# Pacing of the layer-weight loads on the sync queue, and the order of the tensor engine's stages in the feed-forward tile pipeline

A Trainium2 kernel in raw Bass, reviewed for correctness before it was run.

## The reference

~~~python
import numpy as np
import jax
import jax.numpy as jnp
def _softmax(x, axis=-1):
    return jax.nn.softmax(x, axis=axis)
def _gelu(x):
    return jax.nn.gelu(x, approximate=True)
def _silu(x):
    return jax.nn.silu(x)
def _sigmoid(x):
    return jax.nn.sigmoid(x)
def _layernorm(x, axis=-1, eps=1e-05):
    m = jnp.mean(x, axis=axis, keepdims=True)
    v = jnp.var(x, axis=axis, keepdims=True)
    return (x - m) / jnp.sqrt(v + eps)
def _scatter_add(tgt, idx, src, axis=0):
    return tgt.at[idx].add(src)
def _segment_sum(src, seg, n):
    return jax.ops.segment_sum(src, seg, n)
kernel_name = 'mk_adj_ffn_d1_adj_r2_748388'
def setup_inputs(seed: int=0):
    np.random.seed(seed)
    _w = jnp.asarray
    def _rec_inputs():
        import jax
        import jax.numpy as jnp
        _gk = jax.random.key(seed)
        x = -0.0001538 + 1 * jax.random.normal(jax.random.fold_in(_gk, 1), (128, 128, 384), jnp.float32)
        _a = jax.random.bernoulli(jax.random.fold_in(_gk, 2), 0.03125, (128, 128, 128))
        _af = _a.astype(jnp.float32)
        adj = _af
        return (x, adj)
    x, adj = _rec_inputs()
    def _L0_gnn_setup():
        import jax, jax.numpy as jnp
        import numpy as np
        LN_EPS = 1e-12
        def _digcn_forward(hidden_state, adjacency_matrix, Wl, bl, Ws, bs, Wr, br, ln_w, ln_b):
            B, S, D = hidden_state.shape
            temper = jnp.asarray(D, jnp.float32) ** 0.5
            i = jnp.arange(S)
            upper = (i[None, :] > i[:, None]).astype(hidden_state.dtype)
            lower = (i[None, :] < i[:, None]).astype(hidden_state.dtype)
            def layer(h, params):
                wl, b_l, ws, b_s, wr, b_r, g, beta = params
                u = jnp.einsum('bid,bjd->bij', h, h) / temper
                a = jax.nn.softmax(u, axis=-1)
                delta = a * adjacency_matrix
                attn = delta / (jnp.sum(delta, axis=-1, keepdims=True) + 1e-10)
                hl = h @ wl.T + b_l
                hs = h @ ws.T + b_s
                hr = h @ wr.T + b_r
                diag_a = jnp.diagonal(attn, axis1=1, axis2=2)
                ctx = jnp.einsum('bij,bjd->bid', attn * upper, hl) + diag_a[..., None] * hs + jnp.einsum('bij,bjd->bid', attn * lower, hr)
                mean = ctx.mean(-1, keepdims=True)
                var = ctx.var(-1, keepdims=True)
                o = (ctx - mean) / jnp.sqrt(var + LN_EPS) * g + beta
                return (jax.nn.relu(o), None)
            out, _ = jax.lax.scan(layer, hidden_state, (Wl, bl, Ws, bs, Wr, br, ln_w, ln_b))
            return out
        key = jax.random.key(seed)
        ks = jax.random.split(key, 6)
        B, S, D, L = (8, 512, 384, 2)
        scale = (1.0 / D) ** 0.5
        hidden_state = jax.random.normal(ks[0], (B, S, D), jnp.float32)
        adjacency_matrix = (jax.random.uniform(ks[1], (B, S, S)) < 0.05).astype(jnp.float32)
        Wl = jax.random.normal(ks[2], (L, D, D), jnp.float32) * scale
        Ws = jax.random.normal(ks[3], (L, D, D), jnp.float32) * scale
        Wr = jax.random.normal(ks[4], (L, D, D), jnp.float32) * scale
        bl = jnp.zeros((L, D), jnp.float32)
        bs = jnp.zeros((L, D), jnp.float32)
        br = jnp.zeros((L, D), jnp.float32)
        ln_w = jnp.ones((L, D), jnp.float32)
        ln_b = jnp.zeros((L, D), jnp.float32)
        return dict(hidden_state=hidden_state, adjacency_matrix=adjacency_matrix, Wl=Wl, bl=bl, Ws=Ws, bs=bs, Wr=Wr, br=br, ln_w=ln_w, ln_b=ln_b)
    _L0_gnn_all = _L0_gnn_setup()
    _L0_gnn_in = {k: v for k, v in _L0_gnn_all.items() if k in ('Wl', 'bl', 'Ws', 'bs', 'Wr', 'br', 'ln_w', 'ln_b')}
    del _L0_gnn_all
    def _L0_ffn_setup():
        import jax, jax.numpy as jnp
        import numpy as np
        H = 384
        R = 64
        E = 8
        B, S = (8, 1024)
        key = jax.random.key(seed)
        ks = jax.random.split(key, 10)
        s_in = 1.0 / np.sqrt(H)
        s_r = 1.0 / np.sqrt(R)
        return {'x': jax.random.normal(ks[0], (B, S, H), dtype=jnp.float32), 'enc_w': jax.random.uniform(ks[1], (H, R), jnp.float32, -s_in, s_in), 'enc_b': jax.random.uniform(ks[2], (R,), jnp.float32, -s_in, s_in), 'sw_w': jax.random.uniform(ks[3], (R, E), jnp.float32, -s_r, s_r), 'sw_b': jax.random.uniform(ks[4], (E,), jnp.float32, -s_r, s_r), 'w1': jax.random.uniform(ks[5], (E, H, R), jnp.float32, -s_in, s_in), 'b1': jax.random.uniform(ks[6], (E, R), jnp.float32, -s_in, s_in), 'w2': jax.random.uniform(ks[7], (E, R, H), jnp.float32, -s_r, s_r), 'b2': jax.random.uniform(ks[8], (E, H), jnp.float32, -s_r, s_r)}
    _L0_ffn_all = _L0_ffn_setup()
    _L0_ffn_in = {k: v for k, v in _L0_ffn_all.items() if k in ('enc_w', 'enc_b', 'sw_w', 'sw_b', 'w1', 'b1', 'w2', 'b2')}
    del _L0_ffn_all
    return {'x': x, 'adj': adj, 'L0_gnn_Wl': _L0_gnn_in['Wl'], 'L0_gnn_bl': _L0_gnn_in['bl'], 'L0_gnn_Ws': _L0_gnn_in['Ws'], 'L0_gnn_bs': _L0_gnn_in['bs'], 'L0_gnn_Wr': _L0_gnn_in['Wr'], 'L0_gnn_br': _L0_gnn_in['br'], 'L0_gnn_ln_w': _L0_gnn_in['ln_w'], 'L0_gnn_ln_b': _L0_gnn_in['ln_b'], 'L0_ffn_enc_w': _L0_ffn_in['enc_w'], 'L0_ffn_enc_b': _L0_ffn_in['enc_b'], 'L0_ffn_sw_w': _L0_ffn_in['sw_w'], 'L0_ffn_sw_b': _L0_ffn_in['sw_b'], 'L0_ffn_w1': _L0_ffn_in['w1'], 'L0_ffn_b1': _L0_ffn_in['b1'], 'L0_ffn_w2': _L0_ffn_in['w2'], 'L0_ffn_b2': _L0_ffn_in['b2']}
def reference(x, adj, L0_gnn_Wl, L0_gnn_bl, L0_gnn_Ws, L0_gnn_bs, L0_gnn_Wr, L0_gnn_br, L0_gnn_ln_w, L0_gnn_ln_b, L0_ffn_enc_w, L0_ffn_enc_b, L0_ffn_sw_w, L0_ffn_sw_b, L0_ffn_w1, L0_ffn_b1, L0_ffn_w2, L0_ffn_b2):
    import jax
    import jax.numpy as jnp
    def _L0_gnn_ref(hidden_state, adjacency_matrix, Wl, bl, Ws, bs, Wr, br, ln_w, ln_b):
        import jax, jax.numpy as jnp
        import numpy as np
        LN_EPS = 1e-12
        def _digcn_forward(hidden_state, adjacency_matrix, Wl, bl, Ws, bs, Wr, br, ln_w, ln_b):
            B, S, D = hidden_state.shape
            temper = jnp.asarray(D, jnp.float32) ** 0.5
            i = jnp.arange(S)
            upper = (i[None, :] > i[:, None]).astype(hidden_state.dtype)
            lower = (i[None, :] < i[:, None]).astype(hidden_state.dtype)
            def layer(h, params):
                wl, b_l, ws, b_s, wr, b_r, g, beta = params
                u = jnp.einsum('bid,bjd->bij', h, h) / temper
                a = jax.nn.softmax(u, axis=-1)
                delta = a * adjacency_matrix
                attn = delta / (jnp.sum(delta, axis=-1, keepdims=True) + 1e-10)
                hl = h @ wl.T + b_l
                hs = h @ ws.T + b_s
                hr = h @ wr.T + b_r
                diag_a = jnp.diagonal(attn, axis1=1, axis2=2)
                ctx = jnp.einsum('bij,bjd->bid', attn * upper, hl) + diag_a[..., None] * hs + jnp.einsum('bij,bjd->bid', attn * lower, hr)
                mean = ctx.mean(-1, keepdims=True)
                var = ctx.var(-1, keepdims=True)
                o = (ctx - mean) / jnp.sqrt(var + LN_EPS) * g + beta
                return (jax.nn.relu(o), None)
            out, _ = jax.lax.scan(layer, hidden_state, (Wl, bl, Ws, bs, Wr, br, ln_w, ln_b))
            return out
        return _digcn_forward(hidden_state, adjacency_matrix, Wl, bl, Ws, bs, Wr, br, ln_w, ln_b)
    def _L0_ffn_ref(x, enc_w, enc_b, sw_w, sw_b, w1, b1, w2, b2):
        import jax, jax.numpy as jnp
        import numpy as np
        H = 384
        R = 64
        E = 8
        B, S = (8, 1024)
        b, s, d = x.shape
        xt = x.reshape(-1, d)
        x_enc = xt @ enc_w + enc_b
        route_prob = jax.nn.softmax(x_enc @ sw_w + sw_b, axis=-1)
        route_prob_max = jnp.max(route_prob, axis=-1)
        routes = jnp.argmax(route_prob, axis=-1)
        onehot = jax.nn.one_hot(routes, E, dtype=xt.dtype)
        h = jnp.einsum('td,edr->ter', xt, w1) + b1[None]
        h = jax.nn.gelu(h, approximate=False)
        h = h * onehot[..., None]
        out = jnp.einsum('ter,erd->td', h, w2) + onehot @ b2
        out = out * route_prob_max[:, None]
        return out.reshape(b, s, d)
    x = x + _L0_gnn_ref(_layernorm(x, axis=-1), adj, L0_gnn_Wl, L0_gnn_bl, L0_gnn_Ws, L0_gnn_bs, L0_gnn_Wr, L0_gnn_br, L0_gnn_ln_w, L0_gnn_ln_b)
    x = x + _L0_ffn_ref(_layernorm(x, axis=-1), L0_ffn_enc_w, L0_ffn_enc_b, L0_ffn_sw_w, L0_ffn_sw_b, L0_ffn_w1, L0_ffn_b1, L0_ffn_w2, L0_ffn_b2)
    return x
_drawn_inputs = setup_inputs
def setup_inputs(seed=0):
    import zlib
    import numpy as np
    out = dict(_drawn_inputs(seed))
    spreads = {'L0_gnn_bl': (0.0, 0.1),
     'L0_gnn_bs': (0.0, 0.415),
     'L0_gnn_br': (0.0, 0.1),
     'L0_gnn_ln_w': (1.0, 0.2),
     'L0_gnn_ln_b': (0.0, 0.1)}
    factors = {'L0_ffn_enc_b': 8.0, 'L0_ffn_sw_b': 3.521, 'L0_ffn_b1': 31.552, 'L0_ffn_b2': 5.045}
    for name, (base, spread) in spreads.items():
        noise = np.random.default_rng([zlib.crc32(name.encode()), seed]).standard_normal(out[name].shape)
        drawn = base * np.exp(spread * noise) if base else spread * noise
        out[name] = jnp.asarray(drawn.astype(out[name].dtype))
    for name, factor in factors.items():
        out[name] = (out[name] * factor).astype(out[name].dtype)
    return out
~~~

## The kernel before

This version passed the check below.

Parts that the change does not touch are left out, as marked.

~~~python
from contextlib import ExitStack
import numpy as np
import concourse.bass as bass
from concourse import mybir
F32 = mybir.dt.float32
F32R = mybir.dt.float32r
I32 = mybir.dt.int32
U32 = mybir.dt.uint32
ALU = mybir.AluOpType
ACT = mybir.ActivationFunctionType
AX_X = mybir.AxisListType.X
P = 128
LN_INPUT_EPS = 1e-5
LN_LAYER_EPS = 1e-12
DENOM_EPS = 1e-10
ADJS = 4
BODY = 8
HIGH, LOW = 64, 96
def build(nc, x, adj, Wl, bl, Ws, bs, Wr, br, ln_w, ln_b,
          enc_w, enc_b, sw_w, sw_b, w1, b1, w2, b2, out):
    B, S, D = x.shape
    L = Wl.shape[0]
    C = D // P
    E, _, R = w1.shape
    TOKENS = B * S
    T = 2
    TILE = T * P
    TILES = TOKENS // TILE + E
    CAP = TOKENS + TILE
    TAIL = E * CAP
    WORDS = D + 4
    SCALE, SHIFT, PROB, ID = D, D + 1, D + 2, D + 3
    BATCH = 4
    RING = 8
    FRONT, ROUNDER = TILE, float(1 << 23)
# ... lines 36 to 38 left out
    with ctx:
        def sb(name, shape, dt=F32, where=ctx):
            return where.enter_context(nc.sbuf_tensor(name, shape, dt))
        def sem(name):
            return ctx.enter_context(nc.semaphore(name))
        def per_layer(name):
            return [sem(f"{name}{l}") for l in range(L)]
        buckets = nc.dram_tensor("buckets", [TAIL + TILE, WORDS], F32, kind="Internal").ap()
        bank = [ctx.enter_context(nc.psum_tensor(f"bank{k}", [P, 512], F32)) for k in range(8)]
# ... lines 48 to 56 left out
        const_in, ffn_in = sem("const_in"), sem("ffn_in")
        wt_in = [sem(f"wt_in{l}") for l in range(L)]
        zeroed, ident_made, ident_r_made = sem("zeroed"), sem("ident_made"), sem("ident_r_made")
        filled, route_consts_made = sem("filled"), sem("route_consts_made")
# ... lines 61 to 71 left out
        with gnn_ctx:
# ... lines 73 to 187 left out
            setup_bank = bank[1]
            SCORES, EXPO, TURNED = slice(0, P), slice(P, 2 * P), slice(0, P)
            TURNED_X1, TURNED_X1_LAST = slice(2 * P, 4 * P), slice(3 * P, 4 * P)
            PART = P // BATCH
            logit_rows_of = hT_bank[0:2 * E, TURNED_X1_LAST]
            logits_of = turned_bank[:, P:P + BATCH * E]
            places_of = score_bank[:, 2 * P + BATCH * E:2 * P + 2 * BATCH * E]
            ends_of = score_bank[:, 2 * P + 2 * BATCH * E:2 * P + 2 * BATCH * E + E]
            rows_of = score_bank[0:1, 2 * P + 3 * BATCH * E:2 * P + 3 * BATCH * E + TILES]
            experts_of = score_bank[0:1, 2 * P + 3 * BATCH * E + TILES:2 * P + 3 * BATCH * E + 2 * TILES]
            twice_of = hT_bank[:, 0:TILES]
            route_parts = setup_bank[:, C * P:C * P + (C + 1) * E]
            weight_banks = (bank[4], bank[5], bank[6])
            LAG = 2
            UNITS = L * B
            LOOP = 4 * RING
            FIRST, LAST = LAG + 1 + 3 * RING, B - 2 - ADJS
            assert (LAST + 1 - FIRST) % LOOP == 0 and RING % ADJS == 0 and FIRST % 2 == 1
            TURN_LAG, LOGIT_LAG, CHOICE_LAG, PLACE_LAG, SCATTER_LAG = LAG + 2, LAG + 3, LAG + 4, LAG + 5, LAG + 6
            def place(s, l):
                if l == 0:
                    return s if isinstance(s, int) and s < LAG else s * 2 - LAG
                return s + B if isinstance(s, int) and s + LAG >= B else s * 2 + (LAG + 1)
            def known(s, l, key):
                return None if isinstance(s, int) and not 0 <= s < B else (s, l, key)
            def around(i, key, half):
                if half == 0:
                    return (known(i, 0, key), known(i - 1 - LAG, 1, key - 1 - LAG) or known(i - 1, 0, key - 1),
                            known(i - LAG, 1, key - LAG) or known(i + 1, 0, key + 1))
                return (known(i - LAG, 1, key - LAG), known(i, 0, key) or known(i - 1 - LAG, 1, key - 1 - LAG),
                        known(i + 1, 0, key + 1) or known(i + 1 - LAG, 1, key + 1 - LAG))
            def second(i, key, half):
                if isinstance(i, int) and i < LAG:
                    return known(i + 1 - LAG, 1, key + 1 - LAG) or known(i + 2, 0, key + 2)
                if half == 0:
                    return known(i + 1, 0, key + 1) or known(i + 1 - LAG, 1, key + 1 - LAG)
                return (known(i + 1 - LAG, 1, key + 1 - LAG) if known(i + 1, 0, key + 1)
                        else known(i + 2 - LAG, 1, key + 2 - LAG))
            def slots(i, key):
                for half in range(2):
                    u, w, v = around(i, key, half)
                    if u or (isinstance(i, int) and i == B + LAG and half == 0):
                        yield half, u, w, v, second(i, key, half) if u else None
                    else:
                        yield half, None, None, None, None
            def number(u, half):
                n = place(u[0], u[1])
                return n, n % 2 if isinstance(n, int) else half
            def later(n):
                return not isinstance(n, int) or n > 0
            def steps(eng, step):
                for i in range(0, FIRST):
                    step(i, i)
                with eng.Fori(0, (LAST + 1 - FIRST) // LOOP) as some:
                    for k in range(LOOP):
                        step(some * LOOP + (FIRST + k), FIRST + k)
                for i in range(LAST + 1, B + SCATTER_LAG):
                    step(i, i)
            def sample(i, key, lag):
                return None if isinstance(i, int) and not 0 <= i - lag < B else (i - lag, (key - lag) % RING)
            def batch_end(i, key, lag):
                s = sample(i, key, lag)
                return s if s and s[1] % BATCH == BATCH - 1 else None
            def leaving(i, key, half):
                for back in range(2):
                    end = batch_end(i, key, SCATTER_LAG + back)
                    if end and isinstance(end[0], int) and end[0] == B - 1:
                        return [(end[0], end[1], end[1] - n) for n in range(BATCH - 1, -1, -1)] if half == back == 0 else []
                    if end:
                        return [(end[0], end[1], end[1] - (BATCH - 1) + 2 * back + half)]
                return []
            def passed(i):
                return min(UNITS, UNITS - (B + LAG - i)) if isinstance(i, int) and i >= B else 0
            def after(s, batches):
                return not isinstance(s, int) or s >= batches * BATCH
            W_STEP, W_COPIES, PAD_STEP = 2, 4, FIRST - 1
            assert W_STEP + 2 * E + 1 <= FIRST
            def w2_turn(i, half):
                n = 2 * (i - W_STEP) + half if isinstance(i, int) else -1
                return divmod(n, W_COPIES) if 0 <= n < W_COPIES * E else None
            def w2_turn_before(i, half):
                n = 2 * (i - W_STEP) + half - W_COPIES if isinstance(i, int) else -1
                return divmod(n, W_COPIES) if 0 <= n < W_COPIES * E and n % W_COPIES < 2 else None
            CONST_LOADS, BIAS_LOADS, FFN_LOADS = 8, 3, C + 5
            with nc.Block() as block:
                @block.sync
                def _(sp):
                    def load_x(s, k):
                        if not isinstance(s, int) or s > 1:
                            sp.wait_ge(h0_ready, s - 1)
                        sp.dma_start(x_in[k][:], x[s, :, :]).then_inc(x_loaded[k], 16)
                    def load_adj(s, k):
                        if not isinstance(s, int) or s >= ADJS:
                            sp.wait_ge(delta_ready, place(s - ADJS, 1) + 1)
                        sp.dma_start(adj_in[k][:], adj[s, :, :]).then_inc(adj_loaded[k], 16)
                    def load_residual(s):
                        if later(s):
                            sp.wait_ge(x1_ready, s)
                        sp.dma_start(x_res[:], x[s, :, :]).then_inc(xres_loaded, 16)
                    def step(i, key):
                        if known(i + 3, 0, key + 3):
                            load_x(i + 3, (key + 3) % 2)
                        if known(i + 1, 0, key + 1):
                            load_adj(i + 1, (key + 1) % ADJS)
                        if known(i - LAG, 1, key):
                            load_residual(i - LAG)
                    load_x(0, 0)
                    load_adj(0, 0)
                    load_x(1, 1)
                    for l in range(L):
                        for m, w in enumerate((Wl, Ws, Wr)):
                            sp.dma_start(stage[:, m, l, :, :],
                                         w[l, :, :].rearrange("(c p) d -> p c d", p=P)).then_inc(wt_in[l], 16)
                    for m, b in enumerate((bl, bs, br)):
                        sp.dma_start(bias_rep[m][:], b.partition_broadcast(P)).then_inc(bias_loaded, 16)
                    sp.dma_start(gamma[:], ln_w.partition_broadcast(P)).then_inc(const_in, 16)
                    sp.dma_start(beta[:], ln_b.partition_broadcast(P)).then_inc(const_in, 16)
                    for half in range(2):
                        sp.dma_start(b1_col[half * R:(half + 1) * R, :], b1.rearrange("e r -> r e"),
                                     allow_slow_non_contiguous=True).then_inc(const_in, 16)
                    load_x(2, 0)
                    def first_steps(i, key):
                        step(i, key)
                        if isinstance(i, int) and i == PAD_STEP:
                            sp.wait_ge(pads_made, 1)
                            for row in [e * CAP for e in range(E)] + [TAIL]:
                                sp.dma_start(buckets[row:row + TILE, :].rearrange("(p t) w -> p t w", t=T), pads[:]
                                             ).then_inc(pads_stored, 16)
                        if isinstance(i, int) and i == 0:
                            sp.wait_ge(wT_done, 3 * L * C)
                            raw_top, raw_bottom = w2_top[:].bitcast(F32), w2_bottom[:].bitcast(F32)
                            by_row = w2.rearrange("e r d -> r e d")
                            for c in range(C):
                                sp.dma_start(w1_all[:, :, c, :], w1[:, c * P:(c + 1) * P, :].rearrange("e p r -> p e r")
                                             ).then_inc(ffn_in, 16)
                            for half in range(2):
                                sp.dma_start(raw_top[half * R:(half + 1) * R, :, :], by_row).then_inc(ffn_in, 16)
                            sp.dma_start(raw_bottom[0:R, :, :], by_row).then_inc(ffn_in, 16)
                            sp.wait_ge(w2_cleared, 1)
                            for row in (HIGH, LOW):
                                sp.dma_start(raw_bottom[row:row + 1, :, :], b2.rearrange("(o e) d -> o e d", o=1)
                                             ).then_inc(ffn_in, 16)
                    steps(sp, first_steps)
                @block.tensor
                def _(pe):
                    def turn_h(v, n):
                        s, l, key = v
                        if l == 0:
                            pe.wait_ge(h0_ready, s + 1)
                        else:
                            pe.wait_ge(tail_done, place(s, 0) + 1)
                        if later(n):
                            pe.wait_ge(hThi_ready, n)
                        rows = h0 if l == 0 else h1[key % 2]
                        for c in range(C):
                            last = pe.transpose(hT_bank[:, c * P:(c + 1) * P], rows[:, c * P:(c + 1) * P], ident[:])
                        last.then_inc(hT_done, 1)
                    def scores(n):
                        pe.wait_ge(hT_ready, n + 1)
                        if later(n):
                            pe.wait_ge(delta_ready, n)
                        for c in range(C):
                            hc = hT[:, c * P:(c + 1) * P]
                            last = pe.matmul(score_bank[:, SCORES], hc, hc, start=(c == 0), stop=(c == C - 1))
                        last.then_inc(scores_done, 1)
                    def project(o, l, m, k):
                        for c in range(C):
                            hi, lo = hT_hi[k][:, c * P:(c + 1) * P], hT_lo[k][:, c * P:(c + 1) * P]
                            w_hi, w_lo = wT_hi[:, l, m, c, :], wT_lo[:, l, m, c, :]
                            pe.matmul(o, hi, w_hi, start=False, stop=False, skip_group_check=True)
                            pe.matmul(o, hi, w_lo, start=False, stop=False, skip_group_check=True)
                            last = pe.matmul(o, lo, w_hi, start=False, stop=(c == C - 1), skip_group_check=True)
                        return last
                    def project_self(u, n, k):
                        pe.wait_ge(hThi_ready, n + 1)
                        pe.wait_ge(hTlo_ready, n + 1)
                        pe.wait_ge(selfseed_ready, n + 1)
                        project(self_bank[:, 0:D], u[1], 1, k).then_inc(self_done, 1)
                    def project_left(u, n, k):
                        pe.wait_ge(leftseed_ready, n + 1)
                        project(left_bank[:, 0:D], u[1], 0, k).then_inc(left_done, 1)
                    def project_right(u, n, k):
                        pe.wait_ge(rightseed_ready, n + 1)
                        project(right_bank[:, 0:D], u[1], 2, k).then_inc(right_done, 1)
                    def turn_delta(n):
                        pe.wait_ge(delta_ready, n + 1)
                        if isinstance(n, int) and n == 1:
                            pe.wait_ge(route_made, 1)
                        if later(n):
                            pe.wait_ge(deltaTlo_ready, n)
                        pe.transpose(turned_bank[:, TURNED], delta[:], ident[:]).then_inc(deltaT_done, 1)
                    def aggregate(n, k):
                        o = ctx_banks[k][:, 0:D]
                        pe.wait_ge(selfterm_ready, n + 1)
                        pe.wait_ge(leftlo_ready, n + 1)
                        up_hi, up_lo = deltaT_hi[:, 0:P], deltaT_lo[:, 0:P]
                        down_hi, down_lo = deltaT_hi[:, P:2 * P], deltaT_lo[:, P:2 * P]
                        pe.wait_ge(uphi_ready, n + 1)
                        pe.matmul(o, up_hi, left_hi[:], start=False, stop=False, skip_group_check=True)
                        pe.matmul(o, up_hi, left_lo[:], start=False, stop=False, skip_group_check=True)
                        pe.wait_ge(rightlo_ready, n + 1)
                        pe.wait_ge(downhi_ready, n + 1)
                        pe.matmul(o, down_hi, right_hi[:], start=False, stop=False, skip_group_check=True)
                        pe.matmul(o, down_hi, right_lo[:], start=False, stop=False, skip_group_check=True)
                        pe.wait_ge(uplo_ready, n + 1)
                        pe.matmul(o, up_lo, left_hi[:], start=False, stop=False, skip_group_check=True)
                        pe.wait_ge(downlo_ready, n + 1)
                        pe.matmul(o, down_lo, right_hi[:], start=False, stop=True, skip_group_check=True
                                  ).then_inc(ctx_done, 1)
                    def turn_x1_first(s, k, n):
                        pe.wait_ge(x1_ready, s + 1)
                        pe.wait_ge(deltaTlo_ready, n)
                        if later(s):
                            pe.wait_ge(x1Tlo_ready, s)
                        for c in range(2):
                            pe.transpose(turned_bank[:, (2 + c) * P:(3 + c) * P], rows[:, k, c * P:(c + 1) * P], ident[:])
                    def turn_x1_last(s, k, n):
                        pe.wait_ge(hThi_ready, n)
                        if later(s):
                            pe.wait_ge(rows_taken, s)
                        pe.transpose(hT_bank[:, TURNED_X1_LAST], rows[:, k, 2 * P:3 * P], ident[:]).then_inc(x1T_done, 1)
# ... lines 409 to 453 left out
                    def turn_weights(l):
                        pe.wait_ge(wt_in[l], 16 * 3)
                        for m in range(3):
                            for dc in range(C):
# ... lines 458 to 1177 left out
                            ("straight", [[1, 1]], FRONT, TILE), ("lower", [[1, E], [-1, E]], 0, 0), ("position", [[1, T]], 0, T)):
                        pool.iota(per_tile[name][:], pattern=pattern, base=base, channel_multiplier=by_partition,
                                  allow_small_or_imprecise_dtypes=True).then_inc(row_consts, 1)
                    pool.wait_ge(row_consts, 6)
                    pool.nop(nofuse=True)
                    pool.tensor_scalar(per_tile["lower"][:], per_tile["lower"][:], 0.0, None, ALU.is_ge
                                       ).then_inc(route_consts_made, 1)
                    steps(pool, step)
        ffn_ctx = ExitStack()
        with ffn_ctx:
            def ring_sb(n, name, shape, dt=F32):
                return [sb(f"{name}{k}", shape, dt, ffn_ctx) for k in range(n)]
            OUT_RING = 4
            tok = ring_sb(RING, "tok", [P, T, WORDS])
            n2_rows = ring_sb(2, "n2_rows", [P, T, D])
            n2T = ring_sb(2, "n2T", [P, C, TILE])
            w1_pick = ring_sb(2, "w1_pick", [P, C, 2, R])
            b1_pick = ring_sb(2, "b1_pick", [P, 1])
            gelu_out = ring_sb(2, "gelu_out", [P, TILE])
            gelu_top = ring_sb(4, "gelu_top", [P, TILE], F32R)
            gelu_bottom = ring_sb(4, "gelu_bottom", [P, TILE], F32R)
            out_rows = ring_sb(OUT_RING, "out_rows", [P, T, D])
            row_ids = ring_sb(RING, "row_ids", [P, T], I32)
            tok_loaded = [sem(f"tok_loaded{k}") for k in range(RING)]
            stored = [sem(f"stored{k}") for k in range(OUT_RING)]
            ids_kept = sem("ids_kept")
            ones_set = sem("ones_set")
            n2_act_ready, n2_dve_ready, turned, first_copied, last_copied = map(sem, (
                "n2_act_ready", "n2_dve_ready", "turned", "first_copied", "last_copied"))
            w1_picked, b1_picked, hidden_done, gelu_ready, gelu_top_ready, gelu_bottom_ready = map(sem, (
                "w1_picked", "b1_picked", "hidden_done", "gelu_ready", "gelu_top_ready", "gelu_bottom_ready"))
            y_done, y_ready = sem("y_done"), sem("y_ready")
            turn_banks = ((bank[0], bank[1]), (bank[2], bank[3]))
            hidden_banks = (bank[4], bank[5])
            y_banks = (bank[6], bank[7])
            OUTPUT, GELUS, DEPTH = 4, 4, 5
            def tiles(eng, step):
                for i in range(RING):
                    step(i, i)
                with eng.Fori(1, TILES // RING) as block_of:
                    for k in range(RING):
                        step(block_of * RING + k, k)
                for i in range(TILES, TILES + DEPTH):
                    step(i, i % RING)
            def there(j):
                return not isinstance(j, int) or 0 <= j < TILES
            def past(j, n):
                return not isinstance(j, int) or j >= n
            with nc.Block() as block:
                @block.sync
                def _(sp):
                    def load(j, k):
                        if past(j, RING):
                            sp.wait_ge(y_ready, T * (j - RING) + T)
                            sp.nop(nofuse=True)
                            sp.wait_ge(ids_kept, j - RING + 1)
                        row = sp.value_load(tile_row[0:1, j:j + 1] if isinstance(j, int) else
                                            tile_row[0:1, bass.ds(j, 1)], min_val=0, max_val=TAIL)
                        sp.dma_start(tok[k][:], buckets[bass.ds(row, TILE), :].rearrange("(p t) w -> p t w", t=T)
                                     ).then_inc(tok_loaded[k], 16)
                    for k in range(RING):
                        sp.wait_ge(scattered[k], 16 * (B // RING))
                    sp.wait_ge(pads_stored, 16 * (E + 1))
                    sp.wait_ge(tiles_ready, 2)
                    for j in range(RING):
                        load(j, j)
                    with sp.Fori(1, TILES // RING) as block_of:
                        for k in range(RING):
                            load(block_of * RING + k, k)
                    for k in range(OUT_RING):
                        sp.wait_ge(stored[k], 16 * T * (TILES // OUT_RING))
                @block.tensor
                def _(pe):
                    def turn(j, k):
                        pe.wait_ge(n2_act_ready, j + 1)
                        pe.wait_ge(n2_dve_ready, j + 1)
                        if past(j, 2):
                            pe.wait_ge(first_copied, j - 1)
                            pe.wait_ge(last_copied, j - 1)
                        first, last_bank = turn_banks[k % 2]
                        for c in range(C):
                            o = first[:, c * TILE:(c + 1) * TILE] if c < 2 else last_bank[:, 0:TILE]
                            for t in range(T):
                                last = pe.transpose(o[:, t * P:(t + 1) * P],
                                                    n2_rows[k % 2][:, t, c * P:(c + 1) * P], ident[:])
                        last.then_inc(turned, 1)
                    def hidden(j, k):
                        pe.wait_ge(w1_picked, j + 1)
                        pe.wait_ge(first_copied, j + 1)
                        pe.wait_ge(last_copied, j + 1)
                        if past(j, 2):
                            pe.wait_ge(gelu_ready, j - 1)
                        o = hidden_banks[k % 2][:, 0:TILE]
                        for c in range(C):
                            last = pe.matmul(o, w1_pick[k % 2][:, c, :, :].rearrange("p h r -> p (h r)"),
                                             n2T[k % 2][:, c, :], start=(c == 0), stop=(c == C - 1))
                        last.then_inc(hidden_done, 1)
                    def output(j, k):
                        e = pe.value_load(tile_expert[0:1, j:j + 1] if isinstance(j, int) else
                                          tile_expert[0:1, bass.ds(j, 1)], min_val=0, max_val=E - 1)
                        pe.wait_ge(gelu_top_ready, j + 1)
                        pe.wait_ge(gelu_bottom_ready, j + 1)
                        for t in range(T):
                            if past(j, 1):
                                pe.wait_ge(y_ready, T * (j - 1) + t + 1)
                            o, rows = y_banks[t][:, 0:D], slice(t * P, (t + 1) * P)
                            pe.matmul(o, gelu_top[k % GELUS][:, rows], w2_top[:, e, :], start=True, stop=False)
                            pe.matmul(o, gelu_bottom[k % GELUS][:, rows], w2_bottom[:, e, :], start=False, stop=True
                                      ).then_inc(y_done, 1)
                    def step(i, k):
                        if there(i - 2):
                            hidden(i - 2, k - 2)
                        if there(i - 1):
                            turn(i - 1, k - 1)
                        if there(i - OUTPUT):
                            output(i - OUTPUT, (k - OUTPUT) % RING)
                    pe.wait_ge(tiles_ready, 2)
                    pe.wait_ge(ones_set, 3 * GELUS)
                    tiles(pe, step)
                @block.scalar
                def _(act):
                    def normalise(j, k):
                        act.wait_ge(tok_loaded[k], 16 // RING * (j - k) + 16)
                        if past(j, 2):
                            act.wait_ge(turned, j - 1)
                        act.activation(n2_rows[k % 2][:, 0, :], tok[k][:, 0, 0:D], ACT.Identity,
                                       bias=tok[k][:, 0, SHIFT:SHIFT + 1], scale=tok[k][:, 0, SCALE:SCALE + 1]
                                       ).then_inc(n2_act_ready, 1)
                    def pick_w1(j, k):
                        e = act.value_load(tile_expert[0:1, j:j + 1] if isinstance(j, int) else
                                           tile_expert[0:1, bass.ds(j, 1)], min_val=0, max_val=E - 1)
                        if past(j, 2):
                            act.wait_ge(hidden_done, j - 1)
                        act.copy(w1_pick[k % 2][:], w1_all[:, e, :, :].unsqueeze(2).broadcast_to([P, C, 2, R])
                                 ).then_inc(w1_picked, 1)
                        if past(j, 2):
                            act.wait_ge(gelu_ready, j - 1)
                        act.copy(b1_pick[k % 2][:], b1_col[:, bass.ds(e, 1)]).then_inc(b1_picked, 1)
                    def copy_first(j, k):
                        act.wait_ge(turned, j + 1)
                        if past(j, 2):
                            act.wait_ge(hidden_done, j - 1)
                        act.copy(n2T[k % 2][:, 0:2, :].rearrange("p c t -> p (c t)"), turn_banks[k % 2][0][:, 0:2 * TILE]
                                 ).then_inc(first_copied, 1)
                    def gelu(j, k):
                        act.wait_ge(hidden_done, j + 1)
                        act.wait_ge(b1_picked, j + 1)
                        if past(j, 2):
                            act.wait_ge(gelu_top_ready, j - 1)
                            act.wait_ge(gelu_bottom_ready, j - 1)
                        act.activation(gelu_out[k % 2][:], hidden_banks[k % 2][:, 0:TILE], ACT.Gelu,
                                       bias=b1_pick[k % 2][:, 0:1]).then_inc(gelu_ready, 1)
                    def step(i, k):
                        if there(i):
                            normalise(i, k)
                        if there(i - 1):
                            pick_w1(i - 1, k - 1)
                            copy_first(i - 1, k - 1)
                        if there(i - 2):
                            gelu(i - 2, k - 2)
                    act.wait_ge(tiles_ready, 2)
                    tiles(act, step)
                @block.vector
                def _(dve):
                    def normalise(j, k):
                        dve.wait_ge(tok_loaded[k], 16 // RING * (j - k) + 16)
                        if past(j, 2):
                            dve.wait_ge(turned, j - 1)
                        dve.tensor_scalar(n2_rows[k % 2][:, 1, :], tok[k][:, 1, 0:D], tok[k][:, 1, SCALE:SCALE + 1],
                                          tok[k][:, 1, SHIFT:SHIFT + 1], ALU.mult, ALU.add).then_inc(n2_dve_ready, 1)
                    def copy_last(j, k):
                        dve.wait_ge(turned, j + 1)
                        if past(j, 2):
                            dve.wait_ge(hidden_done, j - 1)
                        dve.tensor_copy(n2T[k % 2][:, 2, :], turn_banks[k % 2][1][:, 0:TILE]).then_inc(last_copied, 1)
                    def gelu_high(j, k):
                        dve.wait_ge(gelu_ready, j + 1)
                        if past(j, GELUS):
                            dve.wait_ge(y_done, T * (j - GELUS) + T)
                        dve.tensor_copy(gelu_top[k % GELUS][:], gelu_out[k % 2][:]).then_inc(gelu_top_ready, 1)
                    def gelu_low(j, k):
                        dve.wait_ge(gelu_top_ready, j + 1)
                        dve.tensor_tensor(gelu_bottom[k % GELUS][0:R, :], gelu_out[k % 2][0:R, :],
                                          gelu_top[k % GELUS][0:R, :].bitcast(F32), ALU.subtract
                                          ).then_inc(gelu_bottom_ready, 1)
                    def combine(j, k):
                        for t in range(T):
                            dve.wait_ge(y_done, T * j + t + 1)
                            if past(j, OUT_RING) and t == 0:
                                dve.wait_ge(stored[k % OUT_RING], 16 * T // OUT_RING * (j - OUT_RING - k % OUT_RING) + 16 * T)
                            dve.scalar_tensor_tensor(out_rows[k % OUT_RING][:, t, :], y_banks[t][:, 0:D],
                                                     tok[k][:, t, PROB:PROB + 1], tok[k][:, t, 0:D],
                                                     ALU.mult, ALU.add).then_inc(y_ready, 1)
                    def step(i, k):
                        if there(i - DEPTH):
                            combine(i - DEPTH, (k - DEPTH) % RING)
                        if there(i):
                            normalise(i, k)
                        if there(i - 1):
                            copy_last(i - 1, k - 1)
                        if there(i - 2):
                            gelu_high(i - 2, k - 2)
                            gelu_low(i - 2, k - 2)
                    for k in range(GELUS):
                        dve.memset(gelu_bottom[k][HIGH:P, :].bitcast(F32), 0.0).then_inc(ones_set, 1)
                    dve.wait_ge(ones_set, GELUS)
                    for k in range(GELUS):
                        for row in (HIGH, LOW):
                            dve.memset(gelu_bottom[k][row:row + 1, :].bitcast(F32), 1.0).then_inc(ones_set, 1)
                    tiles(dve, step)
                @block.gpsimd
                def _(pool):
                    def keep_ids(j, k):
                        pool.wait_ge(tok_loaded[k], 16 // RING * (j - k) + 16)
                        if past(j, RING):
                            pool.wait_ge(stored[k % OUT_RING], 16 * T // OUT_RING * (j - RING - k % OUT_RING) + 16 * T)
                        pool.nop(nofuse=True)
                        pool.tensor_tensor(row_ids[k][:], tok[k][:, :, ID].bitcast(I32),
                                           again[:, j, :] if isinstance(j, int) else
                                           again[:, bass.ds(j, 1), :].rearrange("p a t -> p (a t)"), ALU.add
                                           ).then_inc(ids_kept, 1)
                    def store(j, k):
                        pool.wait_ge(ids_kept, j + 1)
                        for t in range(T):
# ... lines 1402 to 1408 left out
                    def step(i, k):
                        if there(i - 2):
                            keep_ids(i - 2, (k - 2) % RING)
                        if there(i - DEPTH):
                            store(i - DEPTH, (k - DEPTH) % RING)
                    pool.wait_ge(tiles_ready, 2 + T)
                    last_token = pool.snap(TOKENS - 1)
                    tiles(pool, step)
_INS = ["x", "adj", "L0_gnn_Wl", "L0_gnn_bl", "L0_gnn_Ws", "L0_gnn_bs", "L0_gnn_Wr", "L0_gnn_br",
        "L0_gnn_ln_w", "L0_gnn_ln_b", "L0_ffn_enc_w", "L0_ffn_enc_b", "L0_ffn_sw_w", "L0_ffn_sw_b",
        "L0_ffn_w1", "L0_ffn_b1", "L0_ffn_w2", "L0_ffn_b2"]
_OUTS = [((128, 128, 384), "float32")]
def kernel(**inputs):
# ... lines 1422 to 1427 left out
    for name in _INS:
        a = _np.ascontiguousarray(inputs[name])
        arrays[f"in_{name}_dram"] = a
        args.append(nc.dram_tensor(f"in_{name}_dram", a.shape, _mybir.dt.from_np(a.dtype), kind="ExternalInput").ap())
    for i, (shape, dtype) in enumerate(_OUTS):
        dt = _mybir.dt.from_np(_np.dtype(dtype))
        args.append(nc.dram_tensor(f"out_{i}_dram", shape, dt, kind="ExternalOutput").ap())
# ... lines 1435 to 1439 left out
~~~

## The change

The sync engine now holds back the second layer's weight loads until first-layer weights have begun to land, so that the data the tensor engine turns first is not competing with data needed later. In the feed-forward phase the tensor engine issues the next tile's transposes before the current tile's hidden matmuls. The scalar and vector engines then get their turned tile earlier, and the hidden matmuls fill the time while those copies run. Results are meant to be unchanged.

~~~diff
--- before.py
+++ after.py
@@ -294,8 +294,10 @@
                     load_x(0, 0)
                     load_adj(0, 0)
                     load_x(1, 1)
                     for l in range(L):
+                        if l > 0:
+                            sp.wait_ge(wt_in[l - 1], 16)
                         for m, w in enumerate((Wl, Ws, Wr)):
                             sp.dma_start(stage[:, m, l, :, :],
                                          w[l, :, :].rearrange("(c p) d -> p c d", p=P)).then_inc(wt_in[l], 16)
                     for m, b in enumerate((bl, bs, br)):
@@ -1284,12 +1286,12 @@
                             pe.matmul(o, gelu_top[k % GELUS][:, rows], w2_top[:, e, :], start=True, stop=False)
                             pe.matmul(o, gelu_bottom[k % GELUS][:, rows], w2_bottom[:, e, :], start=False, stop=True
                                       ).then_inc(y_done, 1)
                     def step(i, k):
+                        if there(i - 1):
+                            turn(i - 1, k - 1)
                         if there(i - 2):
                             hidden(i - 2, k - 2)
-                        if there(i - 1):
-                            turn(i - 1, k - 1)
                         if there(i - OUTPUT):
                             output(i - OUTPUT, (k - OUTPUT) % RING)
                     pe.wait_ge(tiles_ready, 2)
                     pe.wait_ge(ones_set, 3 * GELUS)
~~~

## The check

The check is the build for the chip, then a run in the instruction-level simulator with its race detector on. The run must end, and the outputs must be finite and agree with the reference within bounds. The ways it can end:

A. it passes
B. a data race: two accesses to the same memory (SBUF, PSUM or DRAM) that nothing orders, a PSUM bank conflict among them
C. a semaphore race: a wait that different increments can meet, or an increment or clear that is not ordered with a wait and can change what the wait sees
D. deadlock or hang: instructions wait on each other for ever, whether the build finds the cycle, the simulator stops, or the run times out
E. NaN or inf turns up in an output or on the way
F. wrong values: finite, but they differ from the reference by more than the check allows
G. a read of memory that was never written or still holds another tile's data, or an access out of bounds
H. the build refuses the kernel: no space, an operand or instruction that the hardware rules do not allow, or a check of the builder such as low-precision accumulation
I. the chip stops the program with an error

## The review, before the run

The change has two independent parts: a new wait on the sync engine, and a swap of `turn` and `hidden` on the tensor engine.

**Tensor engine order: deadlock.** PE step i now runs `turn(i-1)`, `hidden(i-2)`, `output(i-4)`.
- `turn(i-1)` needs `normalise(i-1)` from ACT and DVE. Each heads its engine's step i-1, except that DVE runs `combine(i-6)` first.
- ACT's `normalise(i-1)` needs `turned >= i-2`, which is `turn(i-3)` at PE step i-2. DVE's `combine(i-6)` needs `output(i-6)`, also at PE step i-2.
- Earlier ACT work ends with `gelu(i-4)`, which needs `hidden(i-4)`, again PE step i-2.
- `first_copied >= i-2` and `last_copied >= i-2` come from step i-2 of ACT and DVE, and need only `turn(i-3)` and `hidden(i-5)`.
- `hidden(i-2)` needs the pick and copies of step i-1, which need `turn(i-2)` and `hidden(i-4)`.

Everything points to earlier PE steps, so there is no cycle. The old order already waited for ACT work placed after `normalise(i-1)`, so the new order asks for nothing later.

**Tensor engine order: buffers.** Each reuse has its own wait and does not lean on the old order.
- Turn banks 0–3: `pe.wait_ge(first_copied, j - 1)` and the `last_copied` twin.
- `n2_rows`: `wait_ge(turned, j - 1)` on ACT and DVE.
- `n2T` and `w1_pick`: `wait_ge(hidden_done, j - 1)`.
- Hidden banks 4–5: `pe.wait_ge(gelu_ready, j - 1)`.
- Output banks 6–7 keep their `y_ready` wait.

Turn, hidden and output use disjoint PSUM banks, so neither accumulation flags nor collisions change.

**Loop ends.** TILES = 64 + 8 = 72, a multiple of RING = 8. In the tail, i = 72 gives `turn(71)` and `hidden(70)`; i = 73 gives only `hidden(71)` before the output stage. `turned` and `hidden_done` each keep one increment per tile, in order. At the start, `turn(1)` now precedes `hidden(0)`, but it waits for both `n2_*_ready` values to reach 2, which follow the token loads and so the end of routing.

**The sync wait.** The new line is `sp.wait_ge(wt_in[l - 1], 16)`. With L = 2 it runs once, on `wt_in[0]`. Just before it, three DMAs (`Wl`, `Ws`, `Wr`) are issued back to back, each with `.then_inc(wt_in[l], 16)`. Nothing orders their completions.

The semaphore's total is 48 and the wait asks for 16. The first 16 may be the whole of `Wl`, the whole of `Ws` or `Wr`, or a mix of engine increments such as 6 + 5 + 5. The Trainium skill's page "DMA: Bandwidth & Descriptors" says that DMAs on one issuing engine do not complete in FIFO order, and that in-flight DMAs sharing a semaphore can fill each other's count. The same queue therefore does not settle which increment meets the wait.

The wait guards no memory. The layer-1 loads write `stage[:, m, 1, :, :]`, disjoint from layer 0, and PE still uses the full count, `pe.wait_ge(wt_in[l], 16 * 3)`. Values stay correct and no data race follows. It cannot hang either, since the three loads are already issued and depend on nothing later.

What remains is the wait itself, met by different unordered increments, which is a semaphore race in its own right. The visible older waits avoid this shape. `pads_stored` is waited at `16 * (E + 1)`, its full count, and `tok_loaded[k]` has one load in flight per slot. A wait of 48 would have been unambiguous.

**Numerics, shapes, build.** No operand, dtype or arithmetic changes. An extra semaphore wait on SP is legal.

**Least trusted place:** `sp.wait_ge(wt_in[l - 1], 16)`. The remaining doubt is whether the detector treats DMAs on one queue as completing in order.

Chances: A 17%, B 3%, C 75%, D 2%, E 0.5%, F 1%, G 0.5%, H 0.5%, I 0.5%.

Forecast: C

## The result

The version failed with a semaphore race.

~~~text
SemaphoreRace: SP (I-59) waits for semaphore $102 wt_in0 >= 16, which can be met by SP (I-55) (incremented it to 16) and also by SP (I-57) (incremented it to 48): on hardware the wait may pass after either.
~~~

## The repair

A later version passed the same check. Against the failing version:

~~~diff
--- before.py
+++ after.py
@@ -290,19 +290,19 @@
                         if known(i + 1, 0, key + 1):
                             load_adj(i + 1, (key + 1) % ADJS)
                         if known(i - LAG, 1, key):
                             load_residual(i - LAG)
                     load_x(0, 0)
                     load_adj(0, 0)
                     load_x(1, 1)
                     for l in range(L):
                         if l > 0:
-                            sp.wait_ge(wt_in[l - 1], 16)
+                            sp.wait_ge(wt_in[l - 1], 16 * 3)
                         for m, w in enumerate((Wl, Ws, Wr)):
                             sp.dma_start(stage[:, m, l, :, :],
                                          w[l, :, :].rearrange("(c p) d -> p c d", p=P)).then_inc(wt_in[l], 16)
                     for m, b in enumerate((bl, bs, br)):
                         sp.dma_start(bias_rep[m][:], b.partition_broadcast(P)).then_inc(bias_loaded, 16)
                     sp.dma_start(gamma[:], ln_w.partition_broadcast(P)).then_inc(const_in, 16)
                     sp.dma_start(beta[:], ln_b.partition_broadcast(P)).then_inc(const_in, 16)
                     for half in range(2):
                         sp.dma_start(b1_col[half * R:(half + 1) * R, :], b1.rearrange("e r -> r e"),
~~~

## Why

The fault is the new line `sp.wait_ge(wt_in[l - 1], 16)`. With `L = 2` it runs only for `l = 1`, so it waits on `wt_in[0]`. Just before it in code order, the `l = 0` trip has issued three loads, of `Wl`, `Ws` and `Wr`. Each carries `.then_inc(wt_in[l], 16)`, so the semaphore climbs to 48 in total.

The threshold of 16 is one third of that total. Any one of the three loads can supply it, because nothing orders their completions. They are issued in order on one engine, but nothing waits between them.

The tool reports this: the wait "can be met by SP (I-55) (incremented it to 16) and also by SP (I-57) (incremented it to 48)". In that run the increment to 16 was the first on the semaphore and the increment to 48 the third. In another order of completion, the load that finished last here could finish first and meet the wait alone. What has landed when SP goes on is therefore not fixed by the program.

The message does not name the increment to 32. The evidence does not say why.

The race lies in the wait alone and corrupts no data in the code shown. The held-back loads write `stage[:, m, l, :, :]` with `l = 1`, and the loads in flight write the part with `l = 0`. The tensor engine's `turn_weights` begins with `pe.wait_ge(wt_in[l], 16 * 3)`, which needs all three increments.

The repair changes one line, to `sp.wait_ge(wt_in[l - 1], 16 * 3)`. Since 48 is the sum of all three increments, the wait can pass only when every one has arrived. Their order no longer matters.

This is a cure, not a way to quiet the checker, because the condition now has one meaning: all first-layer weights are in. The cost is that the second-layer loads, and the bias, `gamma` and other loads behind them on SP, start later. No timing is shown for either version.

The swap of `turn` and `hidden` in the tensor engine's `step` has nothing to do with the failure. The repair leaves it in place and the repaired version passed, so the swap is sound under this check.

The evidence does not settle whether a separate semaphore for the first load, keeping the earlier release, would also have passed. That form is not run.

## On a chip

Probably no wrong values: the early wait guards no memory in the code shown, and the tensor engine still waits for the full 48, so in that code what would vary is the moment when the second-layer loads, and the loads behind them on SP, start. That the wait can really pass at different points rests on the Trainium skill's page "DMA: Bandwidth & Descriptors", which says that loads sharing a semaphore can fill each other's count and that completion is not first-in, first-out per issuing engine. Nothing shown was run on a chip.

## The review in hindsight

The review was right. The deciding step was to set the threshold against the total, "The semaphore's total is 48 and the wait asks for 16", and then to ask which of three unordered loads supplies the 16.

It also kept two questions apart: whether memory is guarded and whether the wait has one meaning. Having found that "The wait guards no memory", it did not conclude that the version passes, but took the ambiguous wait as a fault in its own right.

Its open doubt was whether the detector takes loads on one queue to complete in order. The message closed that: two increments issued from SP itself were both accepted as able to meet the wait.

Its conclusion on the reordered tensor engine stages was borne out too, since the repaired version keeps that order and passed.

## What to carry to other kernels

When a wait is added on a semaphore that several DMAs in flight share, add up every increment that can be issued before the wait passes and compare the sum with the threshold. A threshold below the sum may be met by different DMAs, even when all were issued from one engine in order. Where nothing waits between those DMAs, check that the wait asks for the full sum and that no later DMA can add to it first, or give the DMA that matters its own semaphore. A wait added only for pacing must meet the same rule as one that guards data.
